# A change to a kernel

A Trainium2 kernel in raw Bass. Each change is traced through the code before it is run; then its result is given, and at the end why.

## The inputs

The reference program's inputs, by name, type and shape:

~~~text
x: float32 [8, 64, 256]
ctx_1024: float32 [8, 1024, 256]
mask_BxSxS2_ik1: int32 [8, 64, 1024]
L0_xattn_w_q: float32 [256, 256]
L0_xattn_w_k: float32 [256, 256]
L0_xattn_w_v: float32 [256, 256]
L0_xattn_w_o: float32 [256, 256]
L0_xattn_b_q: float32 [256]
L0_xattn_b_k: float32 [256]
L0_xattn_b_v: float32 [256]
L0_xattn_b_o: float32 [256]
L0_attn_log_dt: float32 [256, 1]
L0_attn_inv_w_real: float32 [256, 16]
L0_attn_w_imaginary: float32 [256, 16]
L0_attn_B: float32 [256, 16, 2]
L0_attn_P: float32 [1, 256, 16, 2]
L0_attn_C: float32 [256, 16, 2]
L0_attn_D: float32 [256]
L0_ffn_keys: float32 [16, 256]
L0_ffn_w1: float32 [16, 1024, 256]
L0_ffn_b1: float32 [16, 1024]
L0_ffn_w2: float32 [16, 256, 1024]
L0_ffn_b2: float32 [16, 256]
L0_ffn_rw: float32 [16, 256]
L0_ffn_rb: float32 [16]
L1_xattn_gamma: float32 [256]
L1_xattn_beta: float32 [256]
L1_attn_W_in: float32 [1024, 256]
L1_attn_W_out: float32 [256, 512]
L1_attn_W_sB: float32 [16, 512]
L1_attn_W_sC: float32 [16, 512]
L1_attn_W_sD1: float32 [128, 512]
L1_attn_W_sD2: float32 [512, 128]
L1_attn_conv_w: float32 [512, 1, 4]
L1_attn_conv_b: float32 [512]
L1_attn_A_param: float32 [512, 16]
L1_attn_D_param: float32 [512]
L1_ffn_gate_w: float32 [8, 256]
L1_ffn_wg: float32 [8, 128, 256]
L1_ffn_wu: float32 [8, 128, 256]
L1_ffn_wd: float32 [8, 256, 128]
L1_ffn_sg: float32 [128, 256]
L1_ffn_su: float32 [128, 256]
L1_ffn_sd: float32 [256, 128]
~~~

## The kernel

This version passes the check below. Parts that the changes do not touch are left out, as marked.

~~~python
from contextlib import ExitStack
import concourse.bass as bass
import numpy as np
from concourse import mybir
F32 = mybir.dt.float32
F32R = mybir.dt.float32r
I32 = mybir.dt.int32
ACT = mybir.ActivationFunctionType
ALU = mybir.AluOpType
AX = mybir.AxisListType
P = 128
B, S, D = 8, 64, 256
KEYS = 1024
TOK = B * S
TC = TOK // P
# ... lines 16 to 19 left out
PAIRS, PAIR_W = HPC // 2, 2 * DH
EPS = 1e-5
NSTATE, MODES = 16, 5
E0, TOP0, F0 = 16, 4, 1024
# ... lines 24 to 30 left out
UNITS = FC
OVER = E0 - 1
# ... lines 33 to 39 stand in the diff
LAYERS = 6
Q_BANKS, FIRST_BANKS = (2, 3, 5, 6), (4, 7)
# ... lines 42 to 47 left out
UP_BANKS, DOWN_BANKS, TURN_BANK = (0, 1, 7), (4, 5), 6
# ... lines 49 to 59 left out
TABLE, TABLE_W = columns([
# ... lines 61 to 69 left out
ROWS, ROWS_W = columns([("bv", D), ("bo", D), ("gamma", D), ("beta", D), ("rb", E0)])
def part(tile, layout, name):
    a, b = layout[name]
    return tile[:, a:b]
class Order:
    def __init__(self, eng, sem):
        self.eng, self.sem, self.count = eng, sem, 0
    def mark(self, ins):
        self.count += 1
        ins.then_inc(self.sem, 1)
    def settle(self):
        self.eng.wait_ge(self.sem, self.count)
    def step(self, ins):
        self.mark(ins)
        self.settle()
def over(ap, n, axis):
    ap = ap.unsqueeze(axis)
    shape = list(ap.shape)
    shape[axis] = n
    return ap.broadcast_to(shape)
def build(nc, d, out):
    ctx = ExitStack()
    with ctx:
        names = set()
        def sem(name):
            assert name not in names
            names.add(name)
            return ctx.enter_context(nc.semaphore(name))
# ... lines 98 to 100 left out
        def sb(region, name, shape, dt=F32):
            width = int(np.prod(shape[1:])) * 4
            at = place[region]
            place[region] = at + -(-width // 64) * 64
            assert place[region] <= ends[region], (name, region, place[region] - ends[region])
            return nc.alloc_sbuf_tensor_at(name, shape, dt, offset=at)
        first = sb("common", "first", [P, FIRST_W])
        table = sb("common", "table", [P, TABLE_W])
        later = sb("common", "later", [P, LATER_W])
        rows = sb("common", "rows", [P, ROWS_W])
        b2 = sb("common", "b2", [E0, D])
        X = sb("common", "X", [P, TC, D])
        xn = sb("common", "xn", [P, TC, D])
        xnT = sb("common", "xnT", [P, DC, TOK])
        stats = sb("common", "stats", [P, TC, 6])
        moments = sb("common", "moments", [P, TC, 2])
        vareps = sb("common", "vareps", [P, TC])
        rstd = sb("common", "rstd", [P, TC])
        taps = sb("common", "taps", [P, B, DC])
        key_sum = sb("common", "key_sum", [P, DC, E0])
        key_sq = sb("common", "key_sq", [P, DC, E0])
        stat2 = sb("common", "stat2", [P, TC, 4])
        exp_a = sb("common", "exp_a", [P, CC * NSTATE])
        ident = part(table, TABLE, "ident")
# ... lines 125 to 132 left out
        ctx_raw = sb("phase", "ctx_raw", [P, DC, KEYS])
        w_kv = [[sb("phase", f"w_{n}_{part_of}", [P, DC, D], F32R) for part_of in ("hi", "lo")] for n in "kv"]
        k_stack = sb("phase", "k_stack", [P, STACKS, KEYS], F32R)
        V = sb("phase", "V", [P, KC, D])
        probs = [sb("phase", f"probs{k}", [P, KEYS]) for k in range(2)]
        probsT = [sb("phase", f"probsT{k}", [P, KC, PAIRS, P]) for k in range(DC)]
        q_part = [sb("phase", f"q_{n}", [P, STACKS, TOK], F32R) for n in ("hi", "lo")]
        q_stack = [sb("phase", f"q_stack_{n}", [P, STACKS, 4, S], F32R) for n in ("hi", "lo")]
        negmax_raw = [sb("phase", f"negmax_raw{k}", [P, 1]) for k in range(2)]
        negmax = [sb("phase", f"negmax{k}", [P, 1]) for k in range(2)]
        sums = [sb("phase", f"sums{k}", [P, PAIRS]) for k in range(DC)]
        inv_sums = [sb("phase", f"inv_sums{k}", [P, PAIRS]) for k in range(DC)]
        inv_diag = sb("phase", "inv_diag", [P, PAIRS, P])
        own = sb("phase", "own", [P, 2, S])
        attn = sb("phase", "attn", [P, DC, P])
        s4 = {n: sb("phase", "s4_" + n, [P, DC * NSTATE]) for n in ("wr", "wi", "ew")}
        s4v = sb("phase", "s4_v", [P, 7, DC * NSTATE])
        s4t = sb("phase", "s4_t", [P, DC * NSTATE])
        s4g = [sb("phase", f"s4_g{k}", [P, MODES, DC * NSTATE]) for k in range(6)]
        s4p = sb("phase", "s4_p", [P, 8, MODES * DC, NSTATE])
        s4s = sb("phase", "s4_s", [P, 14, MODES, DC])
        s4dt = sb("phase", "s4_dt", [P, DC])
        s4l = [sb("phase", f"s4_l{k}", [P, B, DC, MODES]) for k in range(2)]
        place["phase"] = top
        conv = [sb("phase", f"conv{k}", [P, DC, TOK]) for k in range(2)]
        raw = staged + [sb("phase", f"raw{k % WB}", [P, EW]) for k in range(3, WB + 1)]
        raw = raw[-1:] + raw[:-1]
        mid = [sb("phase", f"mid{k}", [P, P]) for k in range(HB)]
        xT = [sb("phase", f"xT{k}", [P, DC, P]) for k in range(2)]
        y_tile = [sb("phase", f"y_tile{k}", [P, D]) for k in range(YB)]
        logits = sb("phase", "logits", [P, TC, E0])
        sumsq = sb("phase", "sumsq", [P, TC])
        largest = sb("phase", "largest", [P, TC, 8])
        above = sb("phase", "above", [P, TC, E0])
        tied = sb("phase", "tied", [P, TC, E0])
        more = sb("phase", "more", [P, TC])
        rb = sb("phase", "rb", [P, E0])
        best = sb("phase", "best", [P, TC])
# ... lines 171 to 177 stand in the diff
        shift = sb("phase", "shift", [P, E0])
# ... lines 179 to 198 stand in the diff
        sel = sb("common", "sel", [P, TC, E0])
        passed = sb("common", "passed", [P, E0, TC + 2])
        pos = sb("common", "pos", [P, TC, E0])
        by_tile = sb("common", "by_tile", [P, E0])
        first_row = sb("common", "first_row", [P, E0])
        over_row = sb("common", "over_row", [P, E0])
        restart = sb("common", "restart", [P, TC, E0])
# ... lines 206 to 216 stand in the diff
        ctxT2, ctxN2 = [], []
        for p in range(TC):
            ctxT2.append(sb("phase" if p else "stage", f"ctxT2{p}", [P, 2, DC, KEYS]))
            ctxN2.append(sb("phase" if p else "stage", f"ctxN2{p}", [P, 2, KC, D]))
        probs2 = [sb("phase", f"probs2{k}", [P, KEYS]) for k in range(2)]
        probsT2 = [sb("phase", "probsT20", [P, KC, P])]
        mask += [sb("phase", f"mask{p}", [P, KEYS], I32) for p in range(2, TC)]
        place["phase"] = top
        probsT2.append(sb("phase", "probsT21", [P, KC, P]))
        place["phase"] = top
        place["stage"] = base + STAGE_AT
        Bbc = sb("phase", "Bbc", [P, NSTATE, TOK])
        Cbc = sb("phase", "Cbc", [P, NSTATE, TOK])
        a_pad = sb("phase", "a_pad", [P, CC, B, S + KER - 1])
        aT = sb("phase", "aT", [P, CC, TOK])
        gT = sb("phase", "gT", [P, CC, TOK])
        delta = sb("phase", "delta", [P, CC, TOK])
        drive = sb("phase", "drive", [P, CC, TOK])
        conv_acc = sb("phase", "conv_acc", [P, CC, TOK])
        gated_sum = sb("phase", "gated_sum", [P, TOK])
# ... lines 237 to 242 left out
        wf = [sb("phase", f"wf{k}", [P, 3 * D]) for k in range(FB)]
        place["phase"] = top
        f_hi = [sb("phase", f"f_hi{k}", [P, 3 * D], F32R) for k in range(FB)]
        f_lo = [sb("phase", f"f_lo{k}", [P, 3 * D], F32R) for k in range(FB)]
        x1_hi = sb("phase", "x1_hi", [P, DC, TOK], F32R)
        x1_lo = sb("phase", "x1_lo", [P, DC, TOK], F32R)
        act_f = [sb("phase", f"act_f{k}", [P, TOK]) for k in range(FB)]
        hid_f = [sb("phase", f"hid_f{k}", [P, TOK]) for k in range(FB)]
        hid_hi = [sb("phase", f"hid_hi{k}", [P, TOK], F32R) for k in range(FB)]
        hid_lo = [sb("phase", f"hid_lo{k}", [P, TOK], F32R) for k in range(FB)]
        logits1 = sb("phase", "logits1", [P, TC, ROUTED1])
        above1 = sb("phase", "above1", [P, TC, ROUTED1, ROUTED1])
        tied1 = sb("phase", "tied1", [P, TC, ROUTED1, ROUTED1])
        rank1 = sb("phase", "rank1", [P, TC, ROUTED1])
        best1 = sb("phase", "best1", [P, TC])
        gate1 = sb("phase", "gate1", [P, TC, E1])
        banks = ctx.enter_context(nc.psum_tensor("banks", [P, 8, 512], F32))
        def pb(i):
            return banks[:, i, :] if isinstance(i, int) else banks[:, bass.ds(i, 1), :].rearrange("p a n -> p (a n)")
        def two(i):
            return banks[:, 2 * i:2 * i + 2, :].rearrange("p a n -> p (a n)")
        loaded = {n: sem("loaded_" + n) for n in ("x", "first", "table", "later", "rows", "b2")}
# ... lines 265 to 267 left out
        dve_step, pool_step = sem("dve_step"), sem("pool_step")
        stats_ready, moments_ready, var_ready, rstd_ready, xn_ready = (
            sem(n) for n in ("stats_ready", "moments_ready", "var_ready", "rstd_ready", "xn_ready"))
# ... lines 271 to 281 left out
        out_done, x_updated = sem("out_done"), sem("x_updated")
        s4_norm = sem("s4_norm")
        s4_exp, taps_ready = sem("s4_exp"), sem("taps_ready")
        conv_ready, silu_ready, back_done = sem("conv_ready"), sem("silu_ready"), sem("back_done")
        zeroed, sel_ready, counted, slots_ready, scattered = (
# ... lines 287 to 293 stand in the diff
        gate_turned, gateT_ready, bias_done = (sem(n) for n in ("gate_turned", "gateT_ready", "bias_done"))
        up_done, gelu_done, down_done = sem("up_done"), sem("gelu_done"), sem("down_done")
        mask_loaded = sem("mask_loaded")
        ctxT2_loaded, ctxN2_loaded, wf_loaded = raw_loaded[1:], rows_loaded + [zeroed], [loaded[n] for n in ("x", "first", "table")]
# ... lines 298 to 320 left out
            sem(n) for n in ("hid_hi_ready", "hid_lo_ready", "down1_done", "combined1"))
        def starts(m):
# ... lines 323 to 330 stand in the diff
            return 8 * b + (3 + step - sum(last and step > at for at in NEXT_KEYS_AT))
        block = ctx.enter_context(nc.Block())
        @block.sync
        def _(sp):
            sp.dma_start(X[:], d["x"].rearrange("(c p) n -> p c n", p=P)).then_inc(loaded["x"], 16)
            sp.dma_start(table[:], d["table"]).then_inc(loaded["table"], 16)
            sp.dma_start(first[:], d["first"]).then_inc(loaded["first"], 16)
            sp.dma_start(ctx_raw[:], d["ctxT"][0]).then_inc(ctx_loaded, 16)
            sp.dma_start(rows[:], d["rows"]).then_inc(loaded["rows"], 16)
            sp.dma_start(later[:], d["later"]).then_inc(loaded["later"], 16)
            sp.dma_start(b2[:], d["b2"]).then_inc(loaded["b2"], 16)
            with sp.Fori(0, B - 1) as n:
                sp.wait_ge(ctx_lo_ready, DC * n + DC)
                sp.dma_start(ctx_raw[:], d["ctxT"][bass.ds(n + 1, 1)].rearrange("a p c n -> p (a c) n")).then_inc(ctx_loaded, 16)
            def expert(i):
                if i < E0:
                    of = d["w0"][i]
                else:
                    if i == E0:
                        sp.wait_ge(slots_ready, 2)
                    e = sp.value_load(owner[0:1, i - E0:i - E0 + 1], min_val=0, max_val=E0 - 1)
                    of = d["w0"][bass.ds(e, 1)].rearrange("a p n -> p (a n)")
                sp.dma_start(raw[i % WB][:], of).then_inc(raw_loaded[i % WB], 16)
# ... lines 354 to 356 left out
            def context_N(p):
                sp.dma_start(ctxN2[p][:], d["ctxN"][2 * p:2 * p + 2].rearrange("b p k n -> p b k n"))\
                    .then_inc(ctxN2_loaded[p], 16)
            for k, pieces in enumerate((piece_at(B - 2, VALUES_AT[-1]), 8 * B)):
                sp.wait_ge(proj_done, pieces)
# ... lines 362 to 368 stand in the diff
                expert(i)
            sp.wait_ge(x_updated, 2)
            for m in range(TC):
                sp.dma_start(mask[m][:], d["mask"][m * P:(m + 1) * P]).then_inc(mask_loaded, 16)
# ... lines 373 to 380 stand in the diff
                    expert(i + WB)
# ... lines 382 to 391 stand in the diff
            sp.wait_ge(x_updated, 4)
            for k in range(FB):
                sp.dma_start(wf[k][:], d["w1"][k]).then_inc(wf_loaded[k], 16)
            with sp.Fori(0, E1 // FB - 1) as n:
                for k in range(FB):
                    sp.wait_ge(f_lo_ready, FB * n + (k + 1))
                    sp.dma_start(wf[k][:], d["w1"][bass.ds(FB * n + (FB + k), 1)].rearrange("a p n -> p (a n)"))\
                        .then_inc(wf_loaded[k], 16)
            sp.wait_ge(x_updated, LAYERS)
            sp.dma_start(out.rearrange("(c p) n -> p c n", p=P), X[:]).then_inc(stored, 16)
            sp.wait_ge(stored, 16)
        @block.gpsimd
        def _(pool):
            order = Order(pool, pool_step)
            def rstd_of(k, t):
                pool.wait_ge(var_ready, norm_of(k, t))
                nc.gpsimd.tensor_tensor(rstd[:, t:t + 1], vareps[:, t:t + 1], part(table, TABLE, "minus_half")[:, 0:1], ALU.pow)\
                    .then_inc(rstd_ready, 1)
# ... lines 410 to 430 left out
            def filter_taps():
# ... lines 432 to 460 left out
                pool.sem_inc(s4_norm, 1)
# ... lines 462 to 552 left out
                nc.gpsimd.tensor_tensor(taps[:, 0, :], taps[:, 0, :], part(later, LATER, "D"), add).then_inc(taps_ready, 1)
# ... lines 554 to 583 left out
            pool.wait_ge(x_updated, 1)
            nc.gpsimd.memset(zero[:], 0.0).then_inc(pads_ready, 1)
            keys3 = part(later, LATER, "keys").rearrange("p (c e) -> p c e", c=DC)
            rw3 = part(later, LATER, "rw").rearrange("p (c e) -> p c e", c=DC)
            order.step(nc.gpsimd.tensor_tensor(key_sum[:], keys3, keys3, ALU.add))
            nc.gpsimd.tensor_tensor(key_sum[:], key_sum[:], rw3, ALU.add).then_inc(keys_ready, 1)
            order.step(nc.gpsimd.tensor_tensor(key_sq[:], keys3, keys3, ALU.mult))
# ... lines 591 to 602 stand in the diff
                nc.gpsimd.tensor_scalar(mask[p][:].bitcast(F32), mask[p][:], 0, NEG * 16, ALU.is_equal, ALU.mult)\
                    .then_inc(maskneg_ready, 1)
            def rstd_of_pair(p):
# ... lines 606 to 630 stand in the diff
            pool.wait_ge(x_updated, 4)
            nc.gpsimd.memset(a_pad[:, :, :, 0:KER - 1], 0.0).then_inc(pads_ready, 1)
            def injected(m):
                for g in range(GROUPS):
# ... lines 635 to 642 left out
                    nc.gpsimd.tensor_tensor(inject[g % 2][:], Bbc[:, GS * g:GS * (g + 1), :],
                                            over(drive[:, m, :], GS, 1), ALU.mult).then_inc(inject_ready, 1)
# ... lines 645 to 667 left out
        def _(act):
# ... lines 669 to 671 left out
            def token_high(k, in_banks, to, ready, low_ready):
                for c in range(DC):
                    act.wait_ge(xt_done, 2 * k - 5 + c)
                    nc.scalar.activation(to[:, c, :], pb(in_banks[c]), ACT.Copy).then_inc(ready, 1)
# ... lines 676 to 681 left out
            def key_piece(piece, c, half, bank=4):
                act.wait_ge(proj_done, piece)
                for g in range(2):
                    at = slice(64 * g, 64 * g + 64)
                    nc.scalar.activation(k_stack[at, DC * c + g, half * 512:(half + 1) * 512], pb(bank)[at, :], ACT.Identity,
                                         bias=part(first, FIRST, "bk")[at, c:c + 1]).then_inc(k_hi_ready, 1)
            def batch(b, par, last):
                for i in range(8):
# ... lines 690 to 696 left out
                    nc.scalar.activation(probs[i % 2][:], two(i % 2), ACT.Exp, bias=negmax[i % 2][:], scale=0.25,
                                         accum_out=sums[i // PAIRS][:, i % PAIRS:i % PAIRS + 1]).then_inc(exp_done, 1)
# ... lines 699 to 722 left out
            nc.scalar.activation(s4dt[:], part(later, LATER, "log_dt"), ACT.Exp).then_inc(s4_exp, 1)
            nc.scalar.activation(s4["ew"][:], part(later, LATER, "inv_w"), ACT.Exp).then_inc(s4_exp, 1)
# ... lines 725 to 734 left out
            def take_tokens(p, first, banks):
                act.wait_ge(early_turned, first + p + 1)
                nc.scalar.activation(xnT[:, :, p * P:(p + 1) * P], pb(banks[p])[:, 0:DC * P].rearrange("p (c n) -> p c n", c=DC),
# ... lines 738 to 744 stand in the diff
            b1 = part(later, LATER, "b1")
            for i in range(TILES):
                if i < E0:
                    at = UNITS * i
                else:
                    if i == E0:
                        act.wait_ge(slots_ready, 2)
                    at = act.value_load(owner[0:1, i - E0:i - E0 + 1], min_val=0, max_val=E0 - 1) * UNITS
                for u in range(UNITS):
# ... lines 754 to 757 left out
                    nc.scalar.activation(mid[n % HB][:], pb(UP_BANKS[n % 3])[:, 0:P], ACT.Gelu,
                                         bias=b1[:, bass.ds(at + u, 1)]).then_inc(gelu_done, 1)
# ... lines 760 to 763 left out
            def weights2(p):
                k = p % 2
                act.wait_ge(max2_ready, p + 1)
                nc.scalar.activation(probs2[k][:], probs2[k][:], ACT.Exp, bias=stat2[:, p, 0:1], scale=1.0 / 16,
                                     accum_out=stat2[:, p, 1:2]).then_inc(exp2_done, 1)
            def turned_half(p, half, ready):
                act.wait_ge(turned2, 2 * p + 1 + half)
# ... lines 771 to 787 left out
            nc.scalar.activation(xnT[:, 0, TOK - P:TOK], pb(0)[:, TOK - P:TOK], ACT.Copy).then_inc(xt0_ready, 1)
# ... lines 789 to 793 left out
            for m in range(CC):
                act.wait_ge(ag_done, m + 1)
                nc.scalar.activation(conv_acc[:, m, :], pb(2 + m), ACT.Identity, scale=conv_w[:, m, KER - 1:KER],
                                     bias=part(later, LATER, "conv_b")[:, m:m + 1]).then_inc(first_tap, 1)
# ... lines 798 to 803 left out
            nc.scalar.activation(exp_a[:], part(later, LATER, "a_param"), ACT.Exp, scale=-1.0).then_inc(expa_ready, 1)
# ... lines 805 to 865 left out
            act.wait_ge(x_updated, 5)
# ... lines 867 to 889 left out
        def _(dve):
            order = Order(dve, dve_step)
            def norm_stats(k, t):
                nc.vector.bn_stats(stats[:, t, :], X[:, t, :]).then_inc(stats_ready, 1)
            def norm_moments(k, t):
                dve.wait_ge(stats_ready, norm_of(k, t))
                nc.vector.bn_aggr(moments[:, t, :], stats[:, t, :]).then_inc(moments_ready, 1)
            def norm_variance(k, t):
                dve.wait_ge(moments_ready, norm_of(k, t))
# ... lines 899 to 905 stand in the diff
                    for stage, do in enumerate((norm_stats, norm_moments, norm_variance, norm_tile)):
                        if 0 <= i - stage < TC:
                            do(k, i - stage)
            def norm_begin(k, t):
                norm_stats(k, t)
                norm_moments(k, t)
                norm_variance(k, t)
# ... lines 913 to 915 left out
            def token_low(k, in_banks, high, high_ready, to, ready):
                for c in range(DC):
                    dve.wait_ge(high_ready, c + 1)
                    nc.vector.tensor_tensor(to[:, c, :], pb(in_banks[c]), high[:, c, :].bitcast(F32), ALU.subtract).then_inc(ready, 1)
# ... lines 920 to 923 left out
            dve.wait_ge(loaded["rows"], 16)
            dve.wait_ge(xn_ready, norm_of(1, TC - 1))
            nc.vector.tensor_tensor(X[:], X[:], over(part(rows, ROWS, "bo"), TC, 1), ALU.add).then_inc(tile_added, 1)
# ... lines 927 to 932 left out
            def key_piece(k_piece, c, half, bank=4):
                cols = slice(half * 512, (half + 1) * 512)
                for g in range(2):
                    at, to = slice(64 * g, 64 * g + 64), slice(64 - 64 * g, 128 - 64 * g)
# ... lines 937 to 957 left out
            def gather(b, par, c):
# ... lines 959 to 966 left out
                nc.vector.tensor_reduce(attn[:, c, par * S:(par + 1) * S], own[:].rearrange("p h s -> p s h"),
                                        AX.X, ALU.add).then_inc(attn_ready, 1)
            def add_tile(n):
                dve.wait_ge(out_done, n + 1)
                dve.wait_ge(tile_added, n + 1)
                to = X[:, n, :] if isinstance(n, int) else X[:, bass.ds(n, 1), :].rearrange("p t n -> p (t n)")
                nc.vector.tensor_tensor(to, to, pb(7)[:, 256:512], ALU.add).then_inc(tile_added, 1)
            def batch(b, par, last, tile=None):
                later_one = not (isinstance(b, int) and b == 0)
                for i in range(8):
                    dve.wait_ge(scores_done, 8 * b + (i + 1))
                    nc.vector.tensor_reduce(negmax_raw[i % 2][:], two(i % 2),
                                            AX.X, ALU.max, negate=True).then_inc(raw_max, 1)
# ... lines 980 to 1022 left out
            dve.sem_inc(x_updated, 1)
            dve.wait_ge(x_updated, 1)
            norm_begin(2, TC - 1)
            norm_tile(2, TC - 1)
            transposed(2)
            unit = part(table, TABLE, "ones")
            order.step(nc.vector.tensor_tensor_scan(inc[:], unit, unit, 0.0, ALU.mult, ALU.add))
            order.mark(nc.vector.tensor_scalar(by_tile[:], inc[:, 0:E0], float(P), None, ALU.mult))
# ... lines 1031 to 1037 stand in the diff
            order.mark(nc.vector.memset(restart[:, :, 0:1], 0.0))
            order.mark(nc.vector.memset(afresh[:, :, 0:1], 0.0))
# ... lines 1040 to 1042 left out
            for c in range(DC):
                order.step(nc.vector.tensor_scalar(conv[0][:, c, :], xnT[:, c, :], taps[:, 0, c:c + 1], None, ALU.mult))
                for l in range(1, B):
                    later_cols = conv[0][:, c, l * S:TOK]
                    ins = nc.vector.scalar_tensor_tensor(later_cols, xnT[:, c, 0:TOK - l * S], taps[:, l, c:c + 1],
# ... lines 1048 to 1056 left out
            last.then_inc(x_updated, 1)
# ... lines 1058 to 1073 left out
            def router():
                dve.wait_ge(logits_done, 1)
                order.step(nc.vector.tensor_tensor(rb[:], pb(SQUARE_BANK)[:, 0:E0], part(rows, ROWS, "rb"), ALU.add))
                for t in range(TC):
                    dve.wait_ge(logits_done, t + 2)
                    dve.wait_ge(ssq_ready, t + 1)
# ... lines 1080 to 1095 left out
            def centre():
                nc.vector.tensor_tensor(logits[:], logits[:], over(largest[:, :, 0], E0, 2), ALU.subtract).then_inc(centred, 1)
            def count_within():
                order.step(nc.vector.tensor_tensor_scan(flat(nth[:]), flat(restart[:]), flat(sel[:]), 0.0, ALU.mult, ALU.add))
                order.step(nc.vector.tensor_tensor(nth[:], nth[:], sel[:], ALU.mult))
                order.mark(nc.vector.tensor_tensor(chosen[:], over(nth[:], TOP0, 2),
                                                   over(over(inc[:, 0:TOP0], TC, 1), E0, 3), ALU.is_equal))
            def one_hot(i):
                nc.vector.tensor_tensor(hot[i][:], over(pos[:, :, i], P, 2), over(inc[:], TC, 1), ALU.is_equal).then_inc(sel_ready, 1)
            def place_rows():
                dve.wait_ge(counted, 1)
                found = pb(3)[:, 0:E0 * (TC + 1)].rearrange("p (e t) -> p t e", t=TC + 1)
# ... lines 1108 to 1113 stand in the diff
                order.step(nc.vector.tensor_tensor_scan(extra_sum[:], unit[:, 0:E0], extra[:], 0.0, ALU.mult, ALU.add))
                order.step(nc.vector.tensor_tensor(shift[:], extra_sum[:], extra[:], ALU.subtract))
# ... lines 1116 to 1137 stand in the diff
                    dve.wait_ge(up_done, UNITS * (i - 1))
                nc.vector.tensor_copy(xT[i % 2][:].rearrange("p c n -> p (c n)"), pb(TURN_BANK)[:, 0:DC * P]).then_inc(xT_ready, 1)
# ... lines 1140 to 1147 stand in the diff
            count_within()
            centre()
            order.settle()
            place_rows()
            take_rows(0)
            for i in range(1, HOT):
                one_hot(i)
            owners()
# ... lines 1156 to 1173 stand in the diff
                dve.wait_ge(maskneg_ready, p + 1)
                if p >= 2:
                    dve.wait_ge(turned2, 2 * (p - 1))
                order.step(nc.vector.tensor_tensor(probs2[k][:], two(k), mask[p][:].bitcast(F32), ALU.add))
                order.step(nc.vector.tensor_reduce(stat2[:, p, 0:1], probs2[k][:], AX.X, ALU.max))
                nc.vector.tensor_scalar(stat2[:, p, 0:1], stat2[:, p, 0:1], -1.0 / 16, None, ALU.mult).then_inc(max2_ready, 1)
            def normalise(p):
# ... lines 1181 to 1185 left out
                order.step(nc.vector.bn_aggr(moments[:, p, :], stats[:, p, :]))
                nc.vector.tensor_tensor(stat2[:, p, 2:3], moments[:, p, 1:2], stat2[:, p, 1:2], ALU.add).then_inc(pair_var_ready, 1)
                nc.vector.scalar_tensor_tensor(scaled, raw, moments[:, p, 0:1], part(rows, ROWS, "gamma"),
                                               ALU.subtract, ALU.mult).then_inc(mixed_taken, 1)
# ... lines 1190 to 1201 stand in the diff
                    dve.sem_inc(x_updated, 1)
# ... lines 1203 to 1214 stand in the diff
                normalise(p)
                leave(p)
            dve.wait_ge(xt_done, 6)
            nc.vector.tensor_copy(xnT[:, 1, TOK - P:TOK], pb(1)[:, TOK - P:TOK]).then_inc(xt1_ready, 1)
            conv_w = part(later, LATER, "conv_w").rearrange("p (c k) -> p c k", c=CC)
            for m in range(CC):
# ... lines 1221 to 1223 left out
                for k in range(KER - 1):
                    ins = nc.vector.scalar_tensor_tensor(y, a_pad[:, m, :, k:k + S], conv_w[:, m, k:k + 1], y, ALU.mult, ALU.add)
# ... lines 1226 to 1298 left out
            last.then_inc(x_updated, 1)
            dve.wait_ge(x_updated, 5)
            layer_norm(6)
            dve.sem_inc(gu_free, FB)
            token_low(6, X1_BANKS, x1_hi, x1_hi_ready, x1_lo, x1_lo_ready)
            def centre_logits():
# ... lines 1305 to 1307 left out
                nc.vector.tensor_tensor(logits1[:], raw_logits, over(best1[:], ROUTED1, 2), ALU.subtract).then_inc(centred1, 1)
# ... lines 1309 to 1361 left out
        def _(pe):
            def mm(o, lhsT, rhs, start, stop):
                return nc.tensor.matmul(o, lhsT, rhs, start=start, stop=stop)
# ... lines 1365 to 1495 left out
            for h in range(2):
                for t in (2 * h, 2 * h + 1):
                    for c in range(DC):
                        pe.wait_ge(silu_ready, c + 1)
                        last = nc.tensor.transpose(pb(2 + h)[:, (t % 2) * D + c * P:(t % 2) * D + (c + 1) * P],
                                                   conv[1][:, c, t * P:(t + 1) * P], ident)
                last.then_inc(back_done, 1)
# ... lines 1503 to 1509 stand in the diff
                if i:
# ... lines 1511 to 1523 stand in the diff
                    last = nc.tensor.transpose(pb(TURN_BANK)[:, c * P:(c + 1) * P], x_rows[:, i - HOT, c * P:(c + 1) * P], ident)
                last.then_inc(rows_turned, 1)
# ... lines 1526 to 1536 left out
            def down(n):
                i, u = divmod(n, UNITS)
                pe.wait_ge(gelu_done, n + 1)
                if u == 0 and i >= 2:
                    pe.wait_ge(y_taken, i - 1)
                at = EW // 2 + u * D
                mm(pb(DOWN_BANKS[i % 2])[:, 0:D], mid[n % HB][:], raw[i % WB][:, at:at + D], u == 0, u == UNITS - 1).then_inc(down_done, 1)
            def count_rows():
# ... lines 1545 to 1547 left out
                mm(pb(3)[:, 0:E0 * (TC + 1)], ones, passed[:, :, 0:TC + 1], False, True).then_inc(counted, 1)
            def square_keys():
                pe.wait_ge(x_updated, 2)
# ... lines 1551 to 1570 left out
            for n in range(TILES * UNITS):
                i, u = divmod(n, UNITS)
                if u == 0 and i + 1 < TILES:
                    turn_rows(i + 1)
                if n + 2 < TILES * UNITS:
                    up(n + 2)
                down(n)
# ... lines 1578 to 1584 stand in the diff
                    pe.wait_ge(loaded["b2"], 16)
                    for t in range(TC):
                        last = mm(pb(2 + t // 2)[:, (t % 2) * D:(t % 2 + 1) * D], gateT[:, t, :], b2[:], True, True)
# ... lines 1588 to 1600 left out
            def turn2(p):
                pe.wait_ge(exp2_done, p + 1)
                for half in range(2):
                    if p:
                        pe.wait_ge(right2_ready if half else left2_ready, p)
                    for j in range(KC // 2):
                        kc = half * (KC // 2) + j
# ... lines 1608 to 1614 stand in the diff
                    pe.wait_ge(mixed_taken, p - 1)
                for kc in range(KC):
                    for b in range(2):
                        last = mm(pb(6 + p % 2)[64 * b:64 * b + 64, 0:D], probsT2[p % 2][:, kc, S * b:S * (b + 1)], ctxN2[p][:, b, kc, :],
# ... lines 1619 to 1644 left out
            for m in range(CC):
                project_in(pb(2 + m), m, slice(TOK - P if m < EARLY_IN else 0, TOK)).then_inc(ag_done, 1)
# ... lines 1647 to 1661 left out
            for m in range(CC):
                pe.wait_ge(a_ready, m + 1)
                mm(pb(2 + m), w_sd2[:, m * P:(m + 1) * P], lowT[:], True, True).then_inc(step_done, 1)
# ... lines 1665 to 1688 left out
            def sum_states(m, g):
# ... lines 1690 to 1698 left out
                if g == GROUPS - 1:
                    pe.wait_ge(shown_used, GROUPS * (m + 1))
                    pe.sem_inc(y_ready, 1)
# ... lines 1702 to 1777 left out
def _tables():
# ... lines 1779 to 1798 left out
    beta = -often * np.sin(turn)
# ... lines 1800 to 1857 left out
~~~

## The check

Each version is built for the chip and then run in the instruction-level simulator with its race detector on. The run must end, and the outputs must be finite and agree with the reference within bounds. A version can fail by a data race, a semaphore race, a deadlock, NaN or inf, wrong values, a read of memory that it has not written, or a refusal by the build. The simulator fills memory that was never written with NaN and refuses most reads of bytes that still belong to an earlier tile. The race detector takes semaphore waits and drains, with what follows from them, as order. Queue order serves between TensorE's matmuls and transposes, except in the row-tile case below; on another engine it does not order a compute instruction's write after an earlier compute instruction's read, whatever the distance. It also counts as data races, when nothing orders them, two engines on one PSUM bank and 32-partition quadrant, reads included; two matmuls from different row tiles of one tiling mode into one bank and quadrant; and two Pool instructions in which different Q7 cores both read or both write the same 16 partitions, the cores being counted from each operand's start partition. A wait on an engine's compute instruction covers its earlier compute instructions. Most reads of SBUF or PSUM bytes last written under another tensor's name are refused, padding included.

## Change 1, to the kernel above

~~~diff
--- before.py
+++ after.py
@@ -33,7 +33,8 @@
 TILES = E0 + OVER
 WB, HB, YB = 5, 4, 4
 HOT = 3
-X_PIECES = (HOT, HOT + 4, 16, TILES)
+X_PIECES = (HOT, HOT + 4, E0, TILES)
+XW, Z_PARTS = D + 1 + E0, 13
 GS = 2
 GROUPS = NSTATE // GS
 FB = 3
@@ -171,7 +172,6 @@
         gate = sb("phase", "gate", [P, TC, E0])
         gateT = sb("phase", "gateT", [E0, TC, P])
         nth = sb("phase", "nth", [P, TC, E0])
-        chosen = sb("phase", "chosen", [P, TC, TOP0, E0])
         past = sb("phase", "past", [P, E0, TOP0 - 1])
         extra = sb("phase", "extra", [P, E0])
         extra_sum = sb("phase", "extra_sum", [P, E0])
@@ -179,20 +179,28 @@
         shifted = sb("phase", "shifted", [P, TC, E0])
         slot = sb("phase", "slot", [P, TC, E0])
         slot_f = sb("phase", "slot_f", [P, TC, TOP0])
-        ended = sb("phase", "ended", [1, OVER, E0])
-        owner_f = sb("phase", "owner_f", [1, OVER])
-        gate_of = sb("phase", "gate_of", [P, TC, TOP0, E0])
+        owner_f = sb("phase", "owner_f", [P, OVER])
+        hot_meta = sb("phase", "hot_meta", [P, HOT, 1 + E0])
+        over_gate = sb("phase", "over_gate", [P, OVER])
+        spare = sb("phase", "spare", [P, TILES])
+        token_f = sb("phase", "token_f", [P, TILES])
+        token = sb("phase", "token", [P, TILES], I32)
         assert place["phase"] <= top + 72 * 1024, place["phase"] - top
         place["phase"] = top + 72 * 1024
         aliased = place["phase"]
-        x_rows = sb("phase", "x_rows", [P, TILES - HOT, D])
+        x_rows = sb("phase", "x_rows", [P, TILES - HOT, XW])
         hot = [sb("phase", f"hot{i}", [P, TC, P]) for i in range(HOT)]
+        x_ext = sb("phase", "x_ext", [P, TC, XW])
+        ended = sb("phase", "ended", [P, OVER, E0])
+        owner_hot = sb("phase", "owner_hot", [P, OVER, E0])
+        chosen = sb("phase", "chosen", [P, TC, TOP0, E0])
         place["phase"] = aliased + 16 * 1024
-        y_rows = sb("phase", "y_rows", [P, TC * TOP0, D])
+        x_sum = sb("phase", "x_sum", [P, TC, D])
         place["phase"] = aliased
         squares = sb("phase", "squares", [P, TC, D])
         place["common"], common_end = base, place["common"]
-        zero = sb("common", "zero", [P, TILES * D // 8])
+        zero = sb("common", "zero", [P, TILES * XW // Z_PARTS])
+        here = sb("common", "here", [P, 1])
         inc = sb("common", "inc", [P, P])
         picked = sb("common", "picked", [P, E0, TC + 2])
         afresh = sb("common", "afresh", [P, E0, TC + 2])
@@ -206,11 +214,10 @@
         earlier = sb("common", "earlier", [P, P + 1])
         slots = sb("common", "slots", [P, TC * TOP0], I32)
         owner = sb("common", "owner", [1, OVER], I32)
-        gate_top = sb("common", "gate_top", [P, TC, TOP0])
         assert place["common"] <= base + FIRST_W * 4
         place["common"] = common_end
-        x_slots = nc.dram_tensor("x_slots", (TILES * P, D), F32, kind="Internal").ap()
-        y_slots = nc.dram_tensor("y_slots", (TILES * P, D), F32, kind="Internal").ap()
+        x_slots = nc.dram_tensor("x_slots", (TILES * P, XW), F32, kind="Internal").ap()
+        x_added = nc.dram_tensor("x_added", (TOK + P, D), F32, kind="Internal").ap()
         place["phase"] = top
         place["stage"] = base + STAGE_AT
         mask = [sb("phase", f"mask{k}", [P, KEYS], I32) for k in range(2)]
@@ -287,7 +294,7 @@
             sem(n) for n in ("zeroed", "sel_ready", "counted", "slots_ready", "scattered"))
         rows_turned, xT_ready, y_taken = (sem(n) for n in ("rows_turned", "xT_ready", "y_taken"))
         rows_loaded = [sem(f"rows_loaded{k}") for k in range(len(X_PIECES) - 1)]
-        y_stored = [sem(f"y_stored{k}") for k in range(YB)]
+        y_added = sem("y_added")
         gathered = [sem(f"gathered{t}") for t in range(TC)]
         keys_ready, logits_done, ssq_ready = sem("keys_ready"), sem("logits_done"), sem("ssq_ready")
         centred, gate_exp, gate_ready = sem("centred"), sem("gate_exp"), sem("gate_ready")
@@ -323,8 +330,6 @@
             return delta[:, m, :].rearrange("p (b s) -> p b s", b=B)[:, :, 0:1]
         def raw_loads(k):
             return 16 * len(range(k, TILES, WB))
-        def y_stores(k):
-            return 16 * len(range(k, TILES, YB))
         def norm_of(k, t):
             return TC * (k - 1) + t + 1
         def piece_at(b, step, last=False):
@@ -362,7 +367,10 @@
                 expert(k + 1)
             sp.wait_ge(x_updated, 1)
             sp.wait_ge(pads_ready, 1)
-            sp.dma_start(x_slots.rearrange("(p a) n -> p (a n)", p=P).rearrange("p (k n) -> p k n", k=8), over(zero[:], 8, 1))\
+            sp.dma_start(x_slots.rearrange("(p a) n -> p (a n)", p=P).rearrange("p (k n) -> p k n", k=Z_PARTS), over(zero[:], Z_PARTS, 1))\
+                .then_inc(zeroed, 16)
+            half = (TOK + P) * D // P // 2
+            sp.dma_start(x_added.rearrange("(p a) n -> p (a n)", p=P).rearrange("p (k n) -> p k n", k=2), over(zero[:, 0:half], 2, 1))\
                 .then_inc(zeroed, 16)
             sp.wait_ge(taps_ready, 1)
             for i in (0, 3, 4):
@@ -373,8 +381,11 @@
             sp.wait_ge(down_done, UNITS)
             expert(WB)
             sp.wait_ge(scattered, 16 * TC * TOP0)
+            by_row = x_slots.rearrange("(t p) n -> p t n", p=P)
             for k, (a, b) in enumerate(zip(X_PIECES, X_PIECES[1:])):
-                sp.dma_start(x_rows[:, a - HOT:b - HOT, :], x_slots.rearrange("(t p) n -> p t n", p=P)[:, a:b, :]).then_inc(rows_loaded[k], 16)
+                if k == 1:
+                    sp.dma_start(hot_meta[:], by_row[:, 0:HOT, D:XW]).then_inc(rows_loaded[1], 16)
+                sp.dma_start(x_rows[:, a - HOT:b - HOT, :], by_row[:, a:b, :]).then_inc(rows_loaded[k], 16)
             for i in range(TILES):
                 sp.wait_ge(down_done, UNITS * (i + 1))
                 if i and i + WB < TILES:
@@ -382,10 +393,11 @@
                 if i >= TILES - WB and i < TILES - 1:
                     p, normal = divmod(i - (TILES - WB), 2)
                     (context_N if normal else context_T)(p)
-            sp.wait_ge(gathered[0], 16 * TOP0)
+            sp.wait_ge(y_added, 16 * TILES)
+            for t in range(TC):
+                sp.dma_start(x_sum[:, t, :], x_added[t * P:(t + 1) * P, :]).then_inc(gathered[t], 16)
             context_T(2)
             context_N(2)
-            sp.wait_ge(gathered[1], 16 * TOP0)
             context_T(3)
             sp.wait_ge(x_updated, 3)
             context_N(3)
@@ -591,12 +603,13 @@
             nc.gpsimd.tensor_scalar(key_sq[:], key_sq[:], -1.0, 0.0, ALU.mult, ALU.add).then_inc(keys_ready, 1)
             for t in range(TC):
                 rstd_of(3, t)
-            pool.wait_ge(zeroed, 16)
+            pool.wait_ge(zeroed, 32)
             pool.wait_ge(slots_ready, 1)
+            pool.wait_ge(gate_ready, 1)
             for t in range(TC):
                 for j in range(TOP0):
                     k = TOP0 * t + j
-                    nc.gpsimd.indirect_dma_start(x_slots, bass.IndirectOffsetOnAxis(slots[:, k:k + 1], 0), xn[:, t, :], None)\
+                    nc.gpsimd.indirect_dma_start(x_slots, bass.IndirectOffsetOnAxis(slots[:, k:k + 1], 0), x_ext[:, t, :], None)\
                         .then_inc(scattered, 16)
             def mask_term(p):
                 pool.wait_ge(mask_loaded, 16 * TC)
@@ -606,25 +619,18 @@
                 pool.wait_ge(pair_var_ready, p + 1)
                 nc.gpsimd.tensor_tensor(stat2[:, p, 3:4], stat2[:, p, 2:3], part(table, TABLE, "minus_half")[:, 0:1], ALU.pow)\
                     .then_inc(pair_rstd_ready, 1)
-            def store_tile(i):
+            def add_rows(i):
                 pool.wait_ge(y_taken, i + 1)
-                pool.dma_start(y_slots[i * P:(i + 1) * P, :], y_tile[i % YB][:]).then_inc(y_stored[i % YB], 16)
-            def gather_rows(t):
-                for j in range(TOP0):
-                    k = TOP0 * t + j
-                    nc.gpsimd.indirect_dma_start(y_rows[:, k, :], None, y_slots, bass.IndirectOffsetOnAxis(slots[:, k:k + 1], 0))\
-                        .then_inc(gathered[t], 16)
+                if i:
+                    pool.wait_ge(y_added, 16 * i)
+                nc.gpsimd.indirect_dma_start(x_added, bass.IndirectOffsetOnAxis(token[:, i:i + 1], 0), y_tile[i % YB][:], None,
+                                             compute_op=ALU.add).then_inc(y_added, 16)
             for i in range(TILES):
-                store_tile(i)
+                add_rows(i)
                 if i < TC:
                     mask_term(i)
-            for k in range(YB):
-                pool.wait_ge(y_stored[k], y_stores(k))
-            gather_rows(0)
-            for t in range(1, TC):
-                gather_rows(t)
-                rstd_of(4, t - 1)
-            rstd_of(4, TC - 1)
+            for t in range(TC):
+                rstd_of(4, t)
             for p in range(TC):
                 rstd_of_pair(p)
                 rstd_of(5, p)
@@ -738,7 +744,7 @@
                                      ACT.Copy).then_inc(early_ready, 1)
             for t in range(TC):
                 act.wait_ge(xn_ready, norm_of(3, t))
-                nc.scalar.activation(squares[:, t, :], xn[:, t, :], ACT.Square, accum_out=sumsq[:, t:t + 1]).then_inc(ssq_ready, 1)
+                nc.scalar.activation(squares[:, t, :], x_ext[:, t, 0:D], ACT.Square, accum_out=sumsq[:, t:t + 1]).then_inc(ssq_ready, 1)
                 take_tokens(t, 0, ROUTE_BANKS)
             act.wait_ge(centred, 1)
             nc.scalar.activation(gate[:], logits[:], ACT.Exp).then_inc(gate_exp, 1)
@@ -899,7 +905,8 @@
                 nc.vector.tensor_scalar_add(vareps[:, t:t + 1], moments[:, t, 1:2], EPS).then_inc(var_ready, 1)
             def norm_tile(k, t):
                 dve.wait_ge(rstd_ready, norm_of(k, t))
-                nc.vector.tensor_scalar(xn[:, t, :], X[:, t, :], moments[:, t, 0:1], rstd[:, t:t + 1],
+                to = x_ext[:, t, 0:D] if k == 3 else xn[:, t, :]
+                nc.vector.tensor_scalar(to, X[:, t, :], moments[:, t, 0:1], rstd[:, t:t + 1],
                                         ALU.subtract, ALU.mult).then_inc(xn_ready, 1)
             def layer_norm(k):
                 for i in range(TC + 3):
@@ -1031,7 +1038,11 @@
             order.mark(nc.vector.tensor_scalar(first_row[:], inc[:, 0:E0], float(P), -float(P), ALU.mult, ALU.add))
             order.mark(nc.vector.tensor_scalar(over_row[:], inc[:, 0:E0], -float(P), float(P * E0), ALU.mult, ALU.add))
             order.mark(nc.vector.memset(earlier[:, 0:1], 0.0))
-            order.mark(nc.vector.tensor_tensor_scan(earlier[:, 1:P + 1], unit, ident, 0.0, ALU.mult, ALU.add))
+            order.step(nc.vector.tensor_tensor_scan(earlier[:, 1:P + 1], unit, ident, 0.0, ALU.mult, ALU.add))
+            order.step(nc.vector.tensor_reduce(here[:], earlier[:, 0:P], AX.X, ALU.add))
+            order.step(nc.vector.tensor_scalar(here[:], here[:], -1.0, float(P - 1), ALU.mult, ALU.add))
+            order.step(nc.vector.tensor_scalar(x_ext[:, :, D], inc[:, 0:TC], float(P), -float(TOK + P), ALU.mult, ALU.add))
+            order.mark(nc.vector.tensor_scalar(x_ext[:, :, D], x_ext[:, :, D], here[:], None, ALU.add))
             order.mark(nc.vector.memset(picked[:], 0.0))
             order.mark(nc.vector.memset(restart[:], 1.0))
             order.step(nc.vector.memset(afresh[:], 1.0))
@@ -1108,6 +1119,7 @@
                 before, total = found[:, 0:TC, :], found[:, TC, :]
                 order.step(nc.vector.scalar_tensor_tensor(pos[:], before, 1.0, sel[:], ALU.add, ALU.mult))
                 one_hot(0)
+                gates()
                 order.mark(nc.vector.tensor_tensor(slot[:], before, over(first_row[:], TC, 1), ALU.add))
                 order.step(nc.vector.tensor_tensor(past[:], over(total, TOP0 - 1, 2), over(by_tile[:, 0:TOP0 - 1], E0, 1), ALU.is_gt))
                 order.step(nc.vector.tensor_reduce(extra[:], past[:], AX.X, ALU.add))
@@ -1116,22 +1128,43 @@
                 order.step(nc.vector.scalar_tensor_tensor(shift[:], shift[:], float(P), over_row[:], ALU.mult, ALU.add))
                 order.step(nc.vector.scalar_tensor_tensor(shifted[:], before, float(P), over(shift[:], TC, 1), ALU.is_ge, ALU.mult))
                 order.step(nc.vector.tensor_tensor(slot[:], slot[:], shifted[:], ALU.add))
-                order.step(nc.vector.tensor_tensor(gate_of[:], chosen[:], over(slot[:], TOP0, 2), ALU.mult))
-                order.step(nc.vector.tensor_reduce(slot_f[:], gate_of[:], AX.X, ALU.add))
+                order.step(nc.vector.tensor_tensor(chosen[:], chosen[:], over(slot[:], TOP0, 2), ALU.mult))
+                order.step(nc.vector.tensor_reduce(slot_f[:], chosen[:], AX.X, ALU.add))
                 nc.vector.tensor_copy(slots[:], slot_f[:].rearrange("p t j -> p (t j)")).then_inc(slots_ready, 1)
             def owners():
-                order.step(nc.vector.tensor_tensor(ended[:], over(extra_sum[0:1, :], OVER, 1), over(inc[0:1, 0:OVER], E0, 2), ALU.is_lt))
+                order.step(nc.vector.tensor_tensor(ended[:], over(extra_sum[:], OVER, 1), over(inc[:, 0:OVER], E0, 2), ALU.is_lt))
                 order.step(nc.vector.tensor_reduce(owner_f[:], ended[:], AX.X, ALU.add))
-                nc.vector.tensor_scalar(owner[:], owner_f[:], float(E0 - 1), None, ALU.min).then_inc(slots_ready, 1)
+                order.step(nc.vector.tensor_scalar(owner_f[:], owner_f[:], float(E0 - 1), None, ALU.min))
+                nc.vector.tensor_copy(owner[:], owner_f[0:1, :]).then_inc(slots_ready, 1)
+                order.step(nc.vector.tensor_scalar(over_gate[:], owner_f[:], 1.0, None, ALU.add))
+                order.step(nc.vector.tensor_tensor(owner_hot[:], over(over_gate[:], E0, 2), over(inc[:, 0:E0], OVER, 1), ALU.is_equal))
             def gates():
                 dve.wait_ge(gate_exp, 1)
                 order.step(nc.vector.tensor_tensor(gate[:], gate[:], sel[:], ALU.mult))
                 order.step(nc.vector.tensor_reduce(best[:], gate[:], AX.X, ALU.add))
                 order.step(nc.vector.reciprocal(best[:], best[:]))
-                nc.vector.tensor_tensor(gate[:], gate[:], over(best[:], E0, 2), ALU.mult).then_inc(gate_ready, 1)
-                dve.wait_ge(gate_ready, 1)
-                order.step(nc.vector.tensor_tensor(gate_of[:], chosen[:], over(gate[:], TOP0, 2), ALU.mult))
-                order.step(nc.vector.tensor_reduce(gate_top[:], gate_of[:], AX.X, ALU.add))
+                nc.vector.tensor_tensor(x_ext[:, :, D + 1:XW], gate[:], over(best[:], E0, 2), ALU.mult).then_inc(gate_ready, 1)
+            def tokens_of(tiles, found):
+                order.step(nc.vector.tensor_scalar(spare[:, tiles], found, 0.0, here[:], ALU.is_equal, ALU.mult))
+                order.step(nc.vector.scalar_tensor_tensor(token_f[:, tiles], found, float(TOK), spare[:, tiles], ALU.add, ALU.add))
+                order.step(nc.vector.tensor_copy(token[:, tiles], token_f[:, tiles]))
+            def rows_arrive(k):
+                if k == 1:
+                    dve.wait_ge(rows_loaded[1], 32)
+                    tokens_of(slice(0, HOT), hot_meta[:, :, 0])
+                else:
+                    dve.wait_ge(rows_loaded[k], 16)
+                a, b = X_PIECES[k], X_PIECES[k + 1]
+                tokens_of(slice(a, b), x_rows[:, a - HOT:b - HOT, D])
+                if k == 2:
+                    order.step(nc.vector.tensor_tensor(owner_hot[:], owner_hot[:], x_rows[:, E0 - HOT:TILES - HOT, D + 1:XW], ALU.mult))
+                    order.step(nc.vector.tensor_reduce(over_gate[:], owner_hot[:], AX.X, ALU.add))
+            def gate_at(i):
+                if i < HOT:
+                    return hot_meta[:, i, 1 + i:2 + i]
+                if i < E0:
+                    return x_rows[:, i - HOT, D + 1 + i:D + 2 + i]
+                return over_gate[:, i - E0:i - E0 + 1]
             def take_rows(i):
                 dve.wait_ge(rows_turned, i + 1)
                 if i >= 2:
@@ -1140,8 +1173,15 @@
             def take_tile(i):
                 dve.wait_ge(down_done, UNITS * (i + 1))
                 if i >= YB:
-                    dve.wait_ge(y_stored[i % YB], 16 * (i // YB))
-                nc.vector.tensor_copy(y_tile[i % YB][:], pb(DOWN_BANKS[i % 2])[:, 0:D]).then_inc(y_taken, 1)
+                    dve.wait_ge(y_added, 16 * (i - YB + 1))
+                y, o = y_tile[i % YB][:], pb(DOWN_BANKS[i % 2])[:, 0:D]
+                if i < HOT - 1:
+                    order.mark(nc.vector.tensor_copy(y, o))
+                else:
+                    nc.vector.tensor_scalar(y, o, gate_at(i), None, ALU.mult).then_inc(y_taken, 1)
+            def weigh_tile(i):
+                order.settle()
+                nc.vector.tensor_scalar(y_tile[i][:], y_tile[i][:], gate_at(i), None, ALU.mult).then_inc(y_taken, 1)
             dve.wait_ge(x_updated, 2)
             layer_norm(3)
             router()
@@ -1156,18 +1196,20 @@
             for i in range(TILES):
                 if i + 1 < TILES:
                     take_rows(i + 1)
-                if i == 0:
-                    gates()
+                if i == HOT - 1:
+                    for k in range(len(X_PIECES) - 1):
+                        rows_arrive(k)
+                    for j in range(HOT - 1):
+                        weigh_tile(j)
                 if i == 3:
                     dve.wait_ge(bias_done, 1)
                     order.step(nc.vector.tensor_tensor(
                         X[:], X[:], banks[:, 2:4, :].rearrange("p a (t n) -> p (a t) n", n=D), ALU.add))
                 take_tile(i)
-            def combine(t):
-                dve.wait_ge(gathered[t], 16 * TOP0)
-                for j in range(TOP0):
-                    order.step(nc.vector.scalar_tensor_tensor(X[:, t, :], y_rows[:, TOP0 * t + j, :], gate_top[:, t, j:j + 1],
-                                                              X[:, t, :], ALU.mult, ALU.add))
+            def arrive(t):
+                dve.wait_ge(gathered[t], 16)
+                order.step(nc.vector.tensor_tensor(X[:, t, :], X[:, t, :], x_sum[:, t, :], ALU.add))
+                norm_begin(4, t)
             def greatest(p):
                 k = p % 2
                 dve.wait_ge(scores2_done, p + 1)
@@ -1190,12 +1232,6 @@
                 dve.wait_ge(mixed_taken, p + 1)
                 dve.wait_ge(pair_rstd_ready, p + 1)
                 order.mark(nc.vector.scalar_tensor_tensor(X[:, p, :], scaled, stat2[:, p, 3:4], X[:, p, :], ALU.mult, ALU.add))
-            def arrive(t):
-                combine(t)
-                norm_begin(4, t)
-                norm_tile(4, t)
-                dve.wait_ge(xn_ready, norm_of(4, t))
-                order.mark(nc.vector.tensor_tensor(X[:, t, :], X[:, t, :], part(rows, ROWS, "beta"), ALU.add))
             def leave(p):
                 order.settle()
                 if p == TC - 1:
@@ -1203,12 +1239,15 @@
                 norm_begin(5, p)
                 norm_tile(5, p)
             arrive(0)
-            arrive(1)
+            for t in range(TC):
+                if t + 1 < TC:
+                    arrive(t + 1)
+                norm_tile(4, t)
+            dve.wait_ge(xn_ready, norm_of(4, TC - 1))
+            order.mark(nc.vector.tensor_tensor(X[:], X[:], over(part(rows, ROWS, "beta"), TC, 1), ALU.add))
+            dve.sem_inc(x_updated, 1)
             greatest(0)
-            arrive(2)
             greatest(1)
-            arrive(3)
-            dve.sem_inc(x_updated, 1)
             for p in range(TC):
                 if p + 2 < TC:
                     greatest(p + 2)
@@ -1503,7 +1542,8 @@
             def turn_tokens(k, p, banks):
                 pe.wait_ge(xn_ready, norm_of(k, p))
                 for c in range(DC):
-                    last = nc.tensor.transpose(pb(banks[p])[:, c * P:(c + 1) * P], xn[:, p, c * P:(c + 1) * P], ident)
+                    of = x_ext if k == 3 else xn
+                    last = nc.tensor.transpose(pb(banks[p])[:, c * P:(c + 1) * P], of[:, p, c * P:(c + 1) * P], ident)
                 last.then_inc(early_turned, 1)
             def dispatch(i):
                 pe.wait_ge(sel_ready, i + 3)
@@ -1511,13 +1551,13 @@
                     pe.wait_ge(xT_ready, i)
                 for c in range(DC):
                     for t in range(TC):
-                        last = mm(pb(TURN_BANK)[:, c * P:(c + 1) * P], xn[:, t, c * P:(c + 1) * P], hot[i][:, t, :], t == 0, t == TC - 1)
+                        last = mm(pb(TURN_BANK)[:, c * P:(c + 1) * P], x_ext[:, t, c * P:(c + 1) * P], hot[i][:, t, :], t == 0, t == TC - 1)
                 last.then_inc(rows_turned, 1)
             def turn_rows(i):
                 if i < HOT:
                     return dispatch(i)
                 if i in X_PIECES:
-                    pe.wait_ge(rows_loaded[X_PIECES.index(i)], 16)
+                    pe.wait_ge(rows_loaded[X_PIECES.index(i)], 32 if i == X_PIECES[1] else 16)
                 if i:
                     pe.wait_ge(xT_ready, i)
                 for c in range(DC):
@@ -1578,7 +1618,7 @@
                 if i == 2 and u == 5:
                     pe.wait_ge(gate_ready, 1)
                     for t in range(TC):
-                        last = nc.tensor.transpose(pb(3)[0:E0, t * P:(t + 1) * P], gate[:, t, :], ident)
+                        last = nc.tensor.transpose(pb(3)[0:E0, t * P:(t + 1) * P], x_ext[:, t, D + 1:XW], ident)
                     last.then_inc(gate_turned, 1)
                 if i == 3 and u == 2:
                     pe.wait_ge(gateT_ready, 1)
@@ -1608,7 +1648,7 @@
                         last = nc.tensor.transpose(pb(4 + half)[:, j * P:(j + 1) * P], probs2[p % 2][:, kc * P:(kc + 1) * P], ident)
                     last.then_inc(turned2, 1)
             def mix2(p):
-                pe.wait_ge(ctxN2_loaded[p], 32)
+                pe.wait_ge(ctxN2_loaded[p], 48 if p % 2 else 32)
                 pe.wait_ge(left2_ready, p + 1)
                 pe.wait_ge(right2_ready, p + 1)
                 if p >= 2:
~~~

### Trace

1. Hunks in order.
   - Constants: `X_PIECES` stays (3, 7, 16, 31); `XW` = 256+1+16 = 273 and `Z_PARTS` = 13.
   - Tiles: `x_rows` widens. New are `x_ext`, `hot_meta`, `over_gate`, `owner_hot`, `spare`, `token_f`, `token`, `here`, `x_sum`. `chosen` and `ended` move. `gate_of`, `y_rows`, `gate_top` go.
   - DRAM: `x_slots` widens; `x_added` (640 x 256) replaces `y_slots`.
   - Semaphores: `y_added` replaces `y_stored`.
   - SP: two zero fills, `hot_meta` load, `x_sum` loads, changed context waits.
   - Pool: scatter from `x_ext`; serial accumulating scatters replace stores and gathers.
   - ACT and PE: layer 3 reads `x_ext`; two load counts change.
   - DVE: token column, early gates, weighting in `take_tile`, reordered `arrive` and `greatest`.

2. Space. From `aliased`, in bytes: `x_rows` 28·273·4 = 30576, padded to 30592; three `hot` to 36736; `x_ext` 4368, padded 4416, to 41152; `ended` to 42112; `owner_hot` to 43072; `chosen` to 44096. In the pair phase `ctxT2[3]` starts at top+72 KiB, `ctxN2[3]` 16 KiB on, `probs2` at 32768, `probsT2[0]` at 40960 and `mask[2]` at 45056. The masks load early, after `x_updated` 2, and begin above 44096. Common shrinks: `zero` goes from 3968 to 2604 bytes against 64 for `here`. The 72 KiB part loses three tiles of about 1 KiB and gains under 1 KiB.

3. Zero fills. Per partition `x_slots` holds 31·273 = 8463 = 13·651, and `zero` is 651 wide. `x_added` holds 640·256/128 = 1280 = 2·640, and `zero[:, 0:half]` is 640 wide. Both follow `pads_ready`; Pool waits `zeroed` at 32, the full sum. Closed.

4. Token column. `earlier[p, m]` is 1 for m > p, so the reduction over columns 0..127 gives 127−p and `here` = p. The reduce follows an `order.step` that also settles the memset. `x_ext[:, :, D]` is (t+1)·128 − 640 + p, that is token − 512, never zero. In `tokens_of` a filled row gives its token; an empty zero row gives 512 + p. Indices stay under 640 and are unique within one tile, since a tile holds one expert's rows. That meets the Trainium skill's DMA warning that repeated destinations in one accumulating scatter lose addends.

5. Early write of `x_ext`. Column D is written right after `x_updated` 1, before DVE's visible taps use. Does it hit attention tiles? From the printed sizes (if phase starts at top), it may fall on `attn` and `s4` scratch, used by Pool's `filter_taps`. DVE has passed `norm_tile(2, TC - 1)`, which waits `rstd_ready` from Pool. If `filter_taps()` precedes that `rstd_of(2, 3)` on Pool, the wait covers it. Both calls are in left-out lines 554 to 583, so this stays unproved. ACT fills `s4dt` before the routing code, which favours an early call. The attention result itself is consumed before `x_updated` 1.

6. Gates and scatter. `gates()` now waits `gate_exp` inside `place_rows`; `centre()` already ran, so ACT's `centred` wait is met: no cycle. It writes columns 257..272, then `gate_ready`; Pool waits that and `slots_ready`, so every byte of a 273-wide row is written under the name `x_ext`. PE's transpose for `gateT` also waits `gate_ready`. `chosen` is overwritten by its product only after its last use as a mask; the gate no longer needs it.

7. Owners. `extra_sum` comes from a matmul with `ones`, so it exists on all partitions. `owner` copies row 0 after a settled min. `over_gate` = owner+1 compared with `inc` 1..16 gives a one-hot; times the 16 gate columns and reduced gives the owner's gate. Shapes are [P, 15, 16].

8. Piece loads. `rows_loaded` totals are 16, 32, 16. PE at tile 7 waits 32, at 3 and 16 waits 16; DVE waits 16, 32, 16. Pair reuse: `ctxN2_loaded` is those three and `zeroed`, giving 32, 48, 32, 48, and `48 if p % 2 else 32` matches.

9. First trips of the expert loop, with a possible deadlock. Tiles 0 and 1 only `order.mark` a copy. PE's `down` for tile 2 waits `y_taken` 1, which comes from `weigh_tile(0)` in DVE trip 2. DVE first runs `take_rows(3)`, needing `rows_turned` 4 and `up_done` 16. PE issues `turn_rows(3)` before `down(16)`, and its needs are `xT_ready` 3 (DVE trip 1) and `rows_loaded[0]`. SP's loads need only `scattered`, with `down_done` 8 met. Hence DVE reaches `weigh_tile`, which settles the copies and raises `y_taken` to 2. Tile 2 then drains. The question closes at `turn_rows(i + 1)` standing before `down(n)`.

10. Middle and last trips. Tile 15 uses column D+16 = 272 of row 12, in range. Tile 4 waits `y_added` 16, tile 30 waits 432: tile 26's add, same slot 2. Pool's add i waits `y_taken` i+1 and `16 * i`, so only one accumulate is in flight; the read-modify-write hazard the DMA page warns of is excluded and no increments mix. `token` is settled before the first `y_taken`.

11. `x_sum` reads and aliasing. SP waits `y_added` 496 before reading `x_added`. `x_sum` occupies bytes 16384 to 20480, over `x_rows` tiles 18 to 21; their transposes feed the finished adds. `context_T(2)` and `context_N(2)` cover `raw[0]`, `y_tile`, `token`, all finished. `context_T(3)` takes `x_rows`' first 16 KiB. `context_N(3)` covers `x_sum` and waits `x_updated` 3, after each `arrive` step has settled its read.

12. Layer 4 order. Each `arrive(t)` settles its add, then starts the norm; Pool's `rstd_of(4, t)` runs in the same order. The beta add waits `xn_ready` 16, so all `norm_tile` reads of `X` are over. The marked beta add settles at the first `order.step` of `greatest(0)`, before `X` is updated in the pair loop. The `sem_inc` is not a completion of that add, but its printed waiter, SP, touches only `ctxN2[3]`.

13. Lost ordering. `xn_ready` for tiles 2 and 3 used to follow `greatest(0)` and `greatest(1)`, so PE's layer-4 transposes may have leaned on that to enter banks 0 to 3. The banks passed to `turn_tokens` for layer 4 are left out, as is PE's order there. A deadlock is not created, since DVE asks for less before tiles 2 and 3. A bank race is possible but not shown.

14. Operands. `gate_at` gives [P, 1] SBUF scalars beside one PSUM input on VectorE; the accumulate is issued from Pool, where the Trainium skill places accumulating DMAs.

15. Weighing. No certain fault appears. Two unseen places remain: `filter_taps` against the early `x_ext` write, and banks for layer-4 turning; either would be a data race. The riskiest visible access is the accumulate into `x_added`, closed by `pool.wait_ge(y_added, 16 * i)`. The forecast is a pass.

Verdict before the run: it passes the check (chance of passing: 71 in 100).

### Result

The version passed the check.

## Why change 1 passed

A near version failed with a data race:

~~~text
RaceCondition: Single-core race (core 0)
WRITE(owner_f_147) without proper synchronization with prior op READ(owner_f_147) which is DVE instruction #491, but this WRITE is only synchronized with DVE instructions through #490.
Prior Instruction I-4592 : DVE TensorCopy wait:S[dve_step]>=65 out=[dt.int32@owner_177_set:[[15, 1], [1, 15]]] in=[dt.float32@owner_f_147_set:[[15, 1], [1, 15]]]  update:S[slots_ready]++1
[cut]
~~~

From that version to this one:

~~~diff
--- before.py
+++ after.py
@@ -1137,6 +1137,6 @@
                 order.step(nc.vector.tensor_scalar(owner_f[:], owner_f[:], float(E0 - 1), None, ALU.min))
                 nc.vector.tensor_copy(owner[:], owner_f[0:1, :]).then_inc(slots_ready, 1)
-                order.step(nc.vector.tensor_scalar(owner_f[:], owner_f[:], 1.0, None, ALU.add))
-                order.step(nc.vector.tensor_tensor(owner_hot[:], over(owner_f[:], E0, 2), over(inc[:, 0:E0], OVER, 1), ALU.is_equal))
+                order.step(nc.vector.tensor_scalar(over_gate[:], owner_f[:], 1.0, None, ALU.add))
+                order.step(nc.vector.tensor_tensor(owner_hot[:], over(over_gate[:], E0, 2), over(inc[:, 0:E0], OVER, 1), ALU.is_equal))
             def gates():
                 dve.wait_ge(gate_exp, 1)
~~~

The place that broke in the near version is `owners()`. There `nc.vector.tensor_copy(owner[:], owner_f[0:1, :]).then_inc(slots_ready, 1)` reads `owner_f` and signals only `slots_ready`; DVE does not wait on it before its next instruction. The near version then wrote `owner_f[:]` in place with the add of 1.0. The message names that pair: the READ by the DVE TensorCopy into `owner`, and a WRITE of `owner_f` "only synchronized with DVE instructions through #490", the copy being #491.

The deciding rule comes from the check's text and the message: on an engine other than TensorE, queue order does not order a compute instruction's write after an earlier compute instruction's read.

In this version the sum goes to `over_gate[:]`, so two reads of `owner_f` stand side by side and nothing rewrites it. `over_gate` is read by the `owner_hot` compare, closed by `order.step`, and rewritten only later in `rows_arrive(2)`, after settled steps.

The other new risk, accumulating scatters into `x_added`, is kept serial by `pool.wait_ge(y_added, 16 * i)`; rows within one tile are distinct because a tile holds one expert's tokens and its empty slots take index 512 + `here`.

On a chip. No chip run of this version is shown, and a pass in the simulator leaves that open.

The trace in hindsight. The forecast was right. Step 10 closed the accumulate, but step 7 passed over the place where the near version failed: it checked the values of `owner`, `over_gate` and `owner_hot`, and not that the copy to `owner` carries no `dve_step` mark.

False, step 2: "The masks load early, after `x_updated` 2, and begin above 44096." That holds for `mask[2]` and `mask[3]` alone; `mask[0]` and `mask[1]` are placed right after `place["phase"] = top`, so they begin at `top`, below `aliased`, over the two `conv` tiles.



Steps 5 and 13 rested on left-out lines; the pass settles both for the check. Step 9's `up_done` 16 takes `UNITS` as 8, and the line that sets `FC` is left out.

To carry over. When a value is changed in place after a VectorE copy that signals only another engine's semaphore, check that VectorE itself waits for that copy or for a later VectorE compute instruction, or drains, before the write, or that the result goes to another tile.
